# A change to a kernel

A Trainium2 kernel in Tile for eight cores. Each change is traced through the code before it is run; then its result is given, and at the end why.

## The inputs

From the reference program:

~~~python
kernel_name = 'mk_early_fusion_d1_tok_img1024_r4_c20d71'
~~~

The reference program's inputs, by name, type and shape, before any split over the cores:

~~~text
x: bfloat16 [64, 3, 112, 112]
txt: bfloat16 [64, 32, 256]
L0_tok_W1: bfloat16 [768, 256]
L0_tok_b1: bfloat16 [256]
L0_tok_W2: bfloat16 [256, 256]
L0_tok_b2: bfloat16 [256]
L0_attn_w_attn: bfloat16 [768, 256]
L0_attn_w_proj: bfloat16 [256, 256]
L0_ffn_ln1_w: bfloat16 [256]
L0_ffn_ln1_b: bfloat16 [256]
L0_ffn_ln2_w: bfloat16 [256]
L0_ffn_ln2_b: bfloat16 [256]
L0_ffn_attn_gate_w: bfloat16 [256, 8]
L0_ffn_q_w: bfloat16 [8, 256, 128]
L0_ffn_q_b: bfloat16 [8, 128]
L0_ffn_k_w: bfloat16 [256, 128]
L0_ffn_k_b: bfloat16 [128]
L0_ffn_v_w: bfloat16 [256, 128]
L0_ffn_v_b: bfloat16 [128]
L0_ffn_o_w: bfloat16 [8, 128, 256]
L0_ffn_o_b: bfloat16 [8, 256]
L0_ffn_rel_table: bfloat16 [129, 128]
L0_ffn_ff_gate_w: bfloat16 [256, 16]
L0_ffn_ff_w1: bfloat16 [16, 256, 128]
L0_ffn_ff_b1: bfloat16 [16, 128]
L0_ffn_ff_w2: bfloat16 [16, 128, 256]
L0_ffn_ff_b2: bfloat16 [16, 256]
~~~

## The kernel

This version passes the check below.

~~~python
from contextlib import nullcontext
import concourse.bass as bass
import concourse.tile as tile
from concourse import bass_isa, mybir
from concourse.masks import make_identity
BF = mybir.dt.bfloat16
F32 = mybir.dt.float32
AF = mybir.ActivationFunctionType
ALU = mybir.AluOpType
AX = mybir.AxisListType
NI = 8
T = 81
NT = NI * T
D = 256
P = 108
NTILE = NT // P
EPS = 1e-5
SHIFT = 56.0
RC_LO, RC_HI = 1e-36, 1e33
NPE = (5, 10)
ACT_E = (6, 8, 10, 12, 14)
EORD = tuple(range(16))
LAG = 2
PEG = (0, 1)
AHEAD = {("consts", 1): -200}
GRP = (((0, 3),), ((0, 2), (2, 1)))
def input_shard_spec():
    return {
        "x": (("core_a", "core_b", "hbm"), None, None, None),
        "txt": (("core_a", "core_b", "hbm"), None, None),
    }
def kernel(tc: tile.TileContext, ins: dict, outs: list) -> None:
    nc = tc.nc
    out = outs[0]
    W = {k: v for k, v in ins.items()}
    with (
        tc.tile_pool(name="const", bufs=1) as cp,
        tc.tile_pool(name="work", bufs=2) as wp,
        tc.tile_pool(name="psa", bufs=1, space=bass.MemoryType.PSUM) as ppa,
        tc.tile_pool(name="ps2", bufs=2, space=bass.MemoryType.PSUM) as pp2,
        tc.tile_pool(name="ps1", bufs=2, space=bass.MemoryType.PSUM) as pp1,
    ):
        ecm = tc.tile_pool(name="early", bufs=1)
        ep = ecm.__enter__()
        def ps_acc():
            return ppa.tile([128, 1024], F32, name="acc")
        def ps_up():
            return pp2.tile([128, 512], F32, name="up")
        half_now = [1]
        def ps_one(shape, dt=F32):
            return pp1.tile(shape, dt, name="one%d" % half_now[0])
        xs = ep.tile([112, 3, 8, 112], BF, name="xs")
        xap = ins["x"][:, :, :, :].rearrange("b c (gq py) w -> b gq c (py w)", py=8)
        for c in range(3):
            nc.sync.dma_start(out=xs[:, c].rearrange("p a w -> p (a w)"), in_=xap[:, :, c, :])
        nc.scalar.preload_act_table_set("natural_log_exp_and_others")
        w1 = ep.tile([128, 6, D], BF, name="w1")
        nc.sync.dma_start(out=w1[:], in_=W["L0_tok_W1"][:, :].rearrange("(kc p) d -> p kc d", p=128))
        warm = ep.tile([128, 512], BF, name="warm")
        nc.vector.memset(warm[:], 0.0)
        ident = cp.tile([128, 128], BF, name="ident")
        make_identity(nc, ident[:])
        wps = ps_one([128, 512])
        c01 = cp.tile([T, 4, T], BF, name="c01")
        nc.gpsimd.memset(c01[:], 1.0)
        nc.gpsimd.affine_select(out=c01[:], in_=c01[:], pattern=[[0, 4], [1, T]], compare_op=ALU.is_ge, fill=0.0, base=0, channel_multiplier=-1)
        mneg = cp.tile([128, 4, T], BF, name="mneg")
        nc.gpsimd.memset(mneg[:], 0.0)
        nc.gpsimd.affine_select(out=mneg[:T], in_=mneg[:T], pattern=[[0, 4], [1, T]], compare_op=ALU.is_ge, fill=-30000.0, base=0, channel_multiplier=-1)
        kk = ep.tile([T, 1], F32, name="kk")
        nc.gpsimd.iota(kk[:], pattern=[[0, 1]], base=1 - T, channel_multiplier=1, allow_small_or_imprecise_dtypes=True)
        wk = cp.tile([T, 16], F32, name="wk")
        for hd in range(16):
            nc.gpsimd.memset(wk[:, hd:hd + 1], 2.0 ** (-0.5 * (hd + 1)))
        nc.vector.tensor_scalar_mul(wk[:], wk[:], kk[:])
        for k in range(7):
            nc.tensor.matmul(wps[:], warm[:, 0:128], warm[:], start=True, stop=True)
        HORD = [8 * m + 2 * r + par for r in range(4) for m in range(2) for par in range(2)]
        last = nc.scalar.activation(wk[:], wk[:], AF.Exp)
        with tc.issue_after(last.ins):
            tsilu = nc.scalar.preload_act_table_set("silu_and_others")
        vrow = ep.tile([34, 128], BF, name="vrow")
        o = 0
        VOFF = {}
        for nm, n in (("L0_ffn_ln1_w", 2), ("L0_ffn_ln1_b", 2), ("L0_ffn_ln2_w", 2),
                      ("L0_ffn_ln2_b", 2), ("L0_ffn_q_b", 8), ("L0_ffn_k_b", 1), ("L0_ffn_v_b", 1), ("L0_ffn_ff_b1", 16)):
            VOFF[nm] = (o, n)
            o += n
        def load_vec(eng, nm):
            o, n = VOFF[nm]
            a = W[nm]
            eng.dma_start(out=vrow[o:o + n, :], in_=a[:, :] if len(a.shape) == 2 else a[:].rearrange("(n p) -> n p", p=128))
        b1row = ep.tile([2, 128], BF, name="b1row")
        nc.sync.dma_start(out=b1row[:], in_=W["L0_tok_b1"][:].rearrange("(n p) -> n p", p=128))
        w2 = ep.tile([128, 2, D], BF, name="w2")
        nc.sync.dma_start(out=w2[:], in_=W["L0_tok_W2"][:, :].rearrange("(kc p) d -> p kc d", p=128))
        txt = ep.tile([128, 2, D], BF, name="txt")
        nc.sync.dma_start(out=txt[:], in_=ins["txt"][:, :, :].rearrange("(a b) t d -> (b t) a d", a=2))
        b2 = ep.tile([128, D], BF, name="b2")
        nc.vector.memset(b2[:], 0.0)
        nc.sync.dma_start(out=b2[0:1, :], in_=W["L0_tok_b2"][:].rearrange("(o d) -> o d", o=1))
        wa = ep.tile([128, 6, D], BF, name="wa")
        nc.sync.dma_start(out=wa[:], in_=W["L0_attn_w_attn"][:, :].rearrange("(oc p) c -> p oc c", p=128))
        wpn = ep.tile([128, 2, D], BF, name="wpn")
        nc.sync.dma_start(out=wpn[:], in_=W["L0_attn_w_proj"][:, :].rearrange("(oc p) c -> p oc c", p=128))
        for nm in VOFF:
            load_vec(nc.gpsimd, nm)
        kw = cp.tile([128, 2, 128], BF, name="kw")
        nc.sync.dma_start(out=kw[:], in_=W["L0_ffn_k_w"][:, :].rearrange("(c p) h -> p c h", p=128))
        vw = cp.tile([128, 2, 128], BF, name="vw")
        nc.sync.dma_start(out=vw[:], in_=W["L0_ffn_v_w"][:, :].rearrange("(c p) h -> p c h", p=128))
        rt = ep.tile([128, 2, 128], BF, name="rt")
        nc.sync.dma_start(out=rt[:, 0, :], in_=W["L0_ffn_rel_table"][0:128, :])
        nc.sync.dma_start(out=rt[0:1, 1, :], in_=W["L0_ffn_rel_table"][128:129, :])
        agw = cp.tile([128, 2, 8], BF, name="agw")
        nc.sync.dma_start(out=agw[:], in_=W["L0_ffn_attn_gate_w"][:, :].rearrange("(c p) h -> p c h", p=128))
        qw = cp.tile([128, 8, 2, 128], BF, name="qw")
        nc.sync.dma_start(out=qw[:].rearrange("p e c h -> p (e c) h"), in_=W["L0_ffn_q_w"][:, :, :].rearrange("e (c p) h -> p (e c) h", p=128))
        ow = cp.tile([128, 8, D], BF, name="ow")
        nc.sync.dma_start(out=ow[:], in_=W["L0_ffn_o_w"][:, :, :].rearrange("e h d -> h e d"))
        ob = cp.tile([8, D], BF, name="ob")
        nc.sync.dma_start(out=ob[:], in_=W["L0_ffn_o_b"][:, :])
        fgw = cp.tile([128, 2, 16], BF, name="fgw")
        nc.sync.dma_start(out=fgw[:], in_=W["L0_ffn_ff_gate_w"][:, :].rearrange("(c p) h -> p c h", p=128))
        fb2 = cp.tile([16, D], BF, name="fb2")
        nc.sync.dma_start(out=fb2[:], in_=W["L0_ffn_ff_b2"][:, :])
        fw1 = cp.tile([128, 16, 2, 128], BF, name="fw1")
        nc.sync.dma_start(out=fw1[:].rearrange("p e c h -> p (e c) h"), in_=W["L0_ffn_ff_w1"][:, :, :].rearrange("e (c p) h -> p (e c) h", p=128))
        fw2 = cp.tile([128, 16, D], BF, name="fw2")
        nc.sync.dma_start(out=fw2[:], in_=W["L0_ffn_ff_w2"][:, :, :].rearrange("e h d -> h e d"))
        eps_t = cp.tile([128, 1], F32, name="eps_t")
        nc.vector.memset(eps_t[:], EPS)
        eps2_t = cp.tile([128, 1], F32, name="eps2_t")
        nc.vector.memset(eps2_t[:], EPS * EPS)
        shift_t = cp.tile([128, 1], F32, name="shift_t")
        nc.vector.memset(shift_t[:], -SHIFT)
        ones = cp.tile([128, 1], BF, name="ones")
        nc.vector.memset(ones[:], 1.0)
        pm = cp.tile([128, 2], F32, name="pm")
        nc.vector.reduce_sum(
            pm[:].rearrange("p (a o) -> p a o", o=1),
            ident[:].rearrange("p (b a r) -> p a b r", a=2, r=16), axis=AX.XY)
        Sel = ep.tile([128, 4 * T], BF, name="Sel")
        nc.vector.memset(Sel[:], 0.0)
        for i in range(4):
            nc.vector.tensor_copy(Sel[32 * i:32 * i + 32, i * T + 49:(i + 1) * T], ident[32 * i:32 * i + 32, 32 * i:32 * i + 32])
        imask = ep.tile([128, 4, T], BF, name="imask")
        nc.vector.memset(imask[:], 0.0)
        nc.vector.memset(imask[0:1, :, 0:49], 1.0)
        nc.vector.tensor_scalar_mul(pm[:], pm[:], 0.25)
        pT = ep.tile([128, 3, 784], BF, name="pT")
        xr = ep.tile([112, 3, 7, 8, 16], BF, name="xr")
        for c in range(3):
            nc.vector.tensor_copy(xr[:, c], xs[:, c].rearrange("p py (gw px) -> p gw py px", gw=7))
            tp = (ps_up() if c < 2 else ps_acc())[:].bitcast(BF)[:, 0:784].rearrange("p (gw q) -> p gw q", q=112)
            for gw in range(7):
                nc.tensor.transpose(tp[:, gw, :], xr[:, c, gw, :, :].rearrange("p a b -> p (a b)"), ident[:112, :112])
            nc.vector.tensor_copy(pT[:, c], tp.rearrange("p gw q -> p (gw q)"))
        b1T = ep.tile([128, 2], F32, name="b1T")
        tp = ps_one([128, 2], BF)
        nc.tensor.transpose(tp[:], b1row[:], ident[:2, :2])
        nc.vector.tensor_copy(b1T[:], tp[:])
        sT = ep.tile([128, 2, NI, T], BF, name="sT")
        nc.gpsimd.memset(sT[:, :, :, 49:], 0.0)
        half_now[0] = 0
        tps = [ps_one([128, 392]), ps_one([128, 392])]
        half_now[0] = 1
        for kc in range(6):
            for dh in range(2):
                nc.tensor.matmul(tps[dh][:], w1[:, kc, dh * 128:(dh + 1) * 128],
                                 pT[:, kc // 2].rearrange("p (n f) -> p f n", f=2)[:, kc % 2], start=(kc == 0), stop=(kc == 5))
        for b in range(0, NI, 4):
            for dh in range(2):
                with tc.issue_after(tsilu.ins):
                    last = nc.scalar.activation(
                        sT[:, dh, b:b + 4, 0:49].rearrange("p b (gh gw) -> p b gh gw", gw=7),
                        tps[dh][:].rearrange("p (gw b gh) -> p b gh gw", gw=7, b=8)[:, b:b + 4],
                        AF.Silu, bias=b1T[:, dh:dh + 1],
                    )
        with tc.issue_after(last.ins):
            tload = nc.scalar.preload_act_table_set("natural_log_exp_and_others")
        vT = cp.tile([128, 34], F32, name="vT")
        tp = ps_one([128, 34], BF)
        nc.tensor.transpose(tp[:], vrow[:], ident[:34, :34])
        nc.vector.tensor_copy(vT[:], tp[:])
        def vec(nm, i=0):
            return vT[:, VOFF[nm][0] + i:VOFF[nm][0] + i + 1]
        waT = cp.tile([128, 2, 768], BF, name="waT")
        wpT = cp.tile([128, 2, D], BF, name="wpT")
        def weights(_):
            for c in range(2):
                tp = ps_one([128, 768], BF)
                for oc in range(6):
                    nc.tensor.transpose(tp[:, oc * 128:(oc + 1) * 128], wa[:, oc, c * 128:(c + 1) * 128], ident[:])
                nc.scalar.copy(waT[:, c, :], tp[:])
            yield
        def weights2(_):
            tp = ps_one([128, 2, D], BF)
            for c in range(2):
                for oc in range(2):
                    nc.tensor.transpose(tp[:, c, oc * 128:(oc + 1) * 128], wpn[:, oc, c * 128:(c + 1) * 128], ident[:])
            nc.vector.tensor_copy(wpT[:], tp[:])
            yield
        SC = 128.0 ** -0.5
        R = cp.tile([128, 161 + 47], BF, name="R")
        rbe = cp.tile([128, 2], F32, name="rbe")
        vb16 = cp.tile([128, 17], BF, name="vb16")
        nb1 = cp.tile([128, 16], F32, name="nb1")
        def prep(_):
            tp = ps_one([128, 2, 128], BF)
            nc.tensor.transpose(tp[:, 0, :], rt[:, 0, :], ident[:])
            nc.tensor.transpose(tp[:, 1, 0:1], rt[0:1, 1, :], ident[0:1, 0:1])
            nc.vector.tensor_scalar_mul(rbe[:, 0:1], tp[:, 0, 0:1], SC)
            nc.vector.tensor_scalar_mul(rbe[:, 1:2], tp[:, 1, 0:1], SC)
            nc.vector.tensor_scalar_mul(R[:, 16:144], tp[:, 0, :], SC)
            nc.gpsimd.tensor_copy(R[:, 0:16], rbe[:, 0:1].to_broadcast([128, 16]))
            nc.gpsimd.tensor_copy(R[:, 144:208], rbe[:, 1:2].to_broadcast([128, 64]))
            o1 = VOFF["L0_ffn_ff_b1"][0]
            nc.gpsimd.tensor_copy(vb16[:, 0:16], vT[:, o1:o1 + 16])
            nc.gpsimd.tensor_copy(vb16[:, 16:17], vec("L0_ffn_v_b"))
            for e in ACT_E:
                nc.gpsimd.memset(vb16[:, e:e + 1], 0.0)
            nc.gpsimd.tensor_scalar_mul(nb1[:], vT[:, o1:o1 + 16], -1.0)
            yield
        Cm = cp.tile([8, D], BF, name="Cm")
        C2 = cp.tile([16, D], BF, name="C2")
        def consts(_):
            ps = ps_one([128, 2, 24])
            for dc in range(2):
                dsl = slice(dc * 128, (dc + 1) * 128)
                for e in range(8):
                    nc.tensor.matmul(ps[:, dc, e:e + 1], ow[:, e, dsl], vb16[:, 16:17], start=True, stop=True)
                for e in range(16):
                    nc.tensor.matmul(ps[:, dc, 8 + e:9 + e], fw2[:, e, dsl], vb16[:, e:e + 1], start=True, stop=True)
            cs = wp.tile([128, 2, 24], BF, name="cs", bufs=1)
            nc.vector.tensor_copy(cs[:], ps[:])
            yield
            for n, o, dst, add in ((8, 0, Cm, ob), (16, 8, C2, fb2)):
                tp = ps_one([n, 2, 128], BF)
                for dc in range(2):
                    nc.tensor.transpose(tp[:, dc, :], cs[:, dc, o:o + n], ident[:])
                nc.vector.tensor_tensor(dst[:], tp[:].rearrange("p a b -> p (a b)"), add[:], ALU.add)
            yield
        sTf = sT[:].rearrange("p c b t -> p c (b t)")
        h = cp.tile([P, NTILE, D], F32, name="h")
        h1 = cp.tile([P, NTILE, D], F32, name="h1")
        xT = cp.tile([128, 2, NT], BF, name="xT")
        Qm = cp.tile([128, 2, 2, NT], BF, name="Qm")
        kT = cp.tile([128, 2, NT], BF, name="kT")
        Vx = cp.tile([T, NI, 16, 17], BF, name="Vx")
        nc.gpsimd.tensor_copy(Vx[:, :, :, 16], wk[:].rearrange("p (o h) -> p o h", o=1).to_broadcast([T, NI, 16]))
        yT = cp.tile([128, 2, NT], BF, name="yT")
        x1T = cp.tile([128, 2, NT], BF, name="x1T")
        qT = cp.tile([128, 8, NT], BF, name="qT")
        k2T = cp.tile([128, 2, 372], BF, name="k2T")
        nc.gpsimd.memset(k2T[:, :, 324:], 0.0)
        V2 = cp.tile([128, NI, 128], BF, name="V2")
        PT2s = [cp.tile([128, 32 * T + 47], BF, name="PT2%d" % a) for a in range(2)]
        fbfs = [cp.tile([128, 32], BF, name="fbf%d" % a) for a in range(2)]
        G2s = [cp.tile([128, 3, 16], BF, name="G2%d" % a) for a in range(2)]
        for t in (V2, *PT2s, *fbfs, *G2s):
            nc.gpsimd.memset(t[64:128], 0.0)
        PTall = [[cp.tile([T, 16 * T + 47], BF, name="PT%d%d" % (a, k)) for k in range(3)] for a in range(2)]
        for t in PTall[0] + PTall[1]:
            nc.gpsimd.memset(t[:, 16 * T:], 0.0)
        for t in PT2s:
            nc.gpsimd.memset(t[0:64, 32 * T:], 0.0)
        ctT = cp.tile([128, 8, NT], BF, name="ctT")
        gT = cp.tile([8, NT], BF, name="gT")
        x2 = cp.tile([P, NTILE, D], F32, name="x2")
        hx = cp.tile([P, NTILE, D], F32, name="hx")
        x2T = cp.tile([128, 2, NT], BF, name="x2T")
        g2T = cp.tile([16, NT], BF, name="g2T")
        fins = {0: cp.tile([P, 3 * D], BF, name="fin0"), 3: cp.tile([P, 2 * D + 2], BF, name="fin3"), 5: cp.tile([P, D], BF, name="fin5")}
        nc.gpsimd.memset(fins[3][:, 2 * D:], 0.0)
        def bcast(dst, row):
            nc.sync.dma_start(out=dst, in_=row.to_broadcast([128, row.shape[1]]))
        class Norm:
            def __init__(self, ha, nm, sc=1.0, bias=None):
                self.nm, self.sc, self.bias = nm, sc, bias or eps_t
                self.mv = wp.tile([P, 3, 2], F32, name="mv" + nm)
                self.rs = wp.tile([P, 3], F32, name="rs" + nm)
            def tile(self, jj, src):
                st = wp.tile([P, 6], F32, name="st" + self.nm)
                nc.vector.bn_stats(st[:], src)
                nc.vector.bn_aggr(self.mv[:, jj, :], st[:])
                rsqrt(self.rs[:, jj:jj + 1], self.mv[:, jj, 1:2], self.nm, self.sc, self.bias)
        def rsqrt(dst, var, nm, sc=1.0, bias=None):
            ln = wp.tile([P, dst.shape[1]], F32, name="ln" + nm)
            nc.scalar.activation(ln[:], var, AF.Ln, bias=(bias or eps_t)[:P, :], scale=sc)
            nc.scalar.activation(dst, ln[:], AF.Exp, scale=-0.5)
        def to_T(srct, ha, norm, dstT, w=None, b=None, nm=""):
            tp = ps_one([128, 2, 324], BF)
            for jj in range(3):
                xb = wp.tile([P, D], BF, name="xb")
                nc.vector.tensor_scalar(xb[:], srct[:, ha * 3 + jj, :], norm.mv[:, jj, 0:1], norm.rs[:, jj:jj + 1], ALU.subtract, ALU.mult)
                for c in range(2):
                    nc.tensor.transpose(tp[:, c, jj * P:(jj + 1) * P], xb[:, c * 128:(c + 1) * 128], ident[:P, :P])
            sl = slice(ha * 324, (ha + 1) * 324)
            if w is None:
                nc.vector.tensor_copy(dstT[:, :, sl], tp[:])
            else:
                nc.vector.tensor_scalar(dstT[:, 0, sl], tp[:, 0, :], vec(w, 0), vec(b, 0), ALU.mult, ALU.add)
                nc.scalar.activation(dstT[:, 1, sl], tp[:, 1, :], AF.Identity, bias=vec(b, 1), scale=vec(w, 1))
        norms = {}
        def tok_out(ha):
            norms[ha] = Norm(ha, "a")
            for jj in range(3):
                j = ha * 3 + jj
                ps = ps_one([P, D])
                tl = slice(jj * P, (jj + 1) * P)
                nc.tensor.matmul(ps[:], Sel[:, tl], txt[:, ha, :], start=True, stop=False)
                nc.tensor.matmul(ps[:], imask[:].rearrange("o i t -> o (i t)")[:, tl], b2[:], start=False, stop=False)
                for c in range(2):
                    nc.tensor.matmul(ps[:], sTf[:, c, j * P:(j + 1) * P], w2[:, c, :], start=False, stop=(c == 1))
                nc.scalar.copy(h[:, j, :], ps[:])
                norms[ha].tile(jj, ps[:])
                yield
        def attn_qkv(ha):
            to_T(h, ha, norms[ha], xT)
            yield
            sl = slice(ha * 324, (ha + 1) * 324)
            for m in range(2):
                ps = ps_one([128, 324])
                for c in range(2):
                    nc.tensor.matmul(ps[:], waT[:, c, m * 128:(m + 1) * 128], xT[:, c, sl], start=(c == 0), stop=(c == 1))
                nc.scalar.activation(Qm[:, m, 0, sl], ps[:], AF.Copy, scale=pm[:, 0:1])
                nc.vector.tensor_scalar_mul(Qm[:, m, 1, sl], ps[:], pm[:, 1:2])
                ps = ps_up()[:, 0:324] if ha == 0 else ps_one([128, 324])[:]
                for c in range(2):
                    nc.tensor.matmul(ps, waT[:, c, 256 + m * 128:256 + (m + 1) * 128], xT[:, c, sl], start=(c == 0), stop=(c == 1))
                nc.vector.tensor_copy(kT[:, m, sl], ps)
                yield
        def attn_core(ha, safe=False):
            PTs = {}
            def mask_s(S, r):
                if r in PEG:
                    nc.tensor.matmul(S, ident[:], mneg[:].rearrange("p a q -> p (a q)"), start=True, stop=False, skip_group_check=True)
            def mask(PT, r):
                if r in PEG:
                    return
                P4 = PT[:, r * 324:(r + 1) * 324]
                if r == 0:
                    nc.vector.tensor_tensor(P4, P4, c01[:].rearrange("p a q -> p (a q)"), ALU.mult)
                else:
                    P4 = P4.rearrange("p (a q) -> p a q", a=4)
                    nc.gpsimd.affine_select(out=P4, in_=P4, pattern=[[0, 4], [1, T]], compare_op=ALU.is_ge, fill=0.0, base=0, channel_multiplier=-1)
            def exp_bias(r, S, PT):
                for b in range(4):
                    hd = HORD[r * 4 + b]
                    nc.vector.scalar_tensor_tensor(Sf[:, b * T:(b + 1) * T], distm[:], 2.0 ** (-0.5 * (hd + 1)), S[:, b * T:(b + 1) * T],
                                                   ALU.mult, ALU.add)
                exp_safe(PT[:, r * 324:(r + 1) * 324], 324)
            def scores(ii):
                s0 = (ha * 4 + ii) * T
                PT = PTs[ii] = PTall[ha][ii % 3]
                Ss = {2: ps_up(), 3: ps_up()}
                for r in (2, 3):
                    mask_s(Ss[r][:, 0:324], r)
                for m in range(2):
                    for r in (2, 3):
                        nc.tensor.matmul(Ss[r][:T, m * 162:(m + 1) * 162], kT[32 * r:32 * r + 32, m, s0:s0 + T],
                                         Qm[32 * r:32 * r + 32, m, :, s0:s0 + T], start=r not in PEG, stop=r not in PEG or m == 1,
                                         skip_group_check=True)
                for r in (2, 3):
                    if safe:
                        exp_bias(r, Ss[r][:T, 0:324], PT)
                        continue
                    nc.scalar.activation(PT[:, r * 324:(r + 1) * 324], Ss[r][:T, 0:324], AF.Exp)
                    mask(PT, r)
                S2 = ps_acc()
                for r in range(2):
                    mask_s(S2[:, 512 * r:512 * r + 324], r)
                for m in range(2):
                    for r in range(2):
                        o = 512 * r + 162 * m
                        nc.tensor.matmul(S2[:T, o:o + 162], kT[32 * r:32 * r + 32, m, s0:s0 + T],
                                         Qm[32 * r:32 * r + 32, m, :, s0:s0 + T], start=r not in PEG, stop=r not in PEG or m == 1,
                                         skip_group_check=True)
                if safe:
                    for r in range(2):
                        exp_bias(r, S2[:T, 512 * r:512 * r + 324], PT)
                else:
                    nc.scalar.activation(PT[:, 0:648].rearrange("p (a b) -> p a b", a=2),
                                         S2[:T, :].rearrange("p (a b) -> p a b", a=2)[:, :, 0:324], AF.Exp)
                    for r in range(2):
                        mask(PT, r)
            yb = wp.tile([T, 4, 16, 16], BF, name="yb")
            def values(ii):
                i = ha * 4 + ii
                PT = PTs[ii]
                yps = ps_one([128, 16, 17])
                for idx, hd in enumerate(HORD):
                    nc.tensor.matmul(yps[:, hd, :], PT[:, idx * T:idx * T + 128], Vx[:, i, hd, :], start=True, stop=True)
                rc = rcA[:, i, :]
                nc.vector.reciprocal(rc, yps[:T, :, 16])
                nc.vector.tensor_tensor(yb[:, ii], yps[:T, :, 0:16], rc.rearrange("p (a o) -> p a o", o=1).to_broadcast([T, 16, 16]), ALU.mult)
            def vproj(i2):
                ps = ps_one([128, 2, D])
                i0 = ha * 4 + i2 * 2
                for ii in range(2):
                    for c in range(2):
                        nc.tensor.matmul(ps[:T, ii, :], xT[:, c, (i0 + ii) * T:(i0 + ii + 1) * T], waT[:, c, 512:768], start=(c == 0), stop=(c == 1))
                pv = ps[:T].rearrange("p i (hh d) -> p i hh d", d=16)
                if safe:
                    nc.scalar.copy(Vx[:, i0:i0 + 2, :, 0:16], pv)
                    nc.vector.memset(Vx[:, i0:i0 + 2, :, 16:17], 1.0)
                else:
                    nc.vector.tensor_tensor(Vx[:, i0:i0 + 2, :, 0:16], pv,
                                            wk[:].rearrange("p (o h e) -> p o h e", o=1, e=1).to_broadcast([T, 2, 16, 16]), ALU.mult)
            scores(0)
            yield
            for ii in range(4):
                if ii < 3:
                    scores(ii + 1)
                    yield
                if ii < 2:
                    vproj(ii)
                    yield
                values(ii)
                yield
            tp = ps_one([128, 2, 4, 82], BF)
            for ii in range(4):
                for c in range(2):
                    nc.tensor.transpose(tp[:, c, ii, 0:T], yb[:, ii].rearrange("p a b -> p (a b)")[:, c * 128:(c + 1) * 128], ident[:T, :T])
            sl = slice(ha * 324, (ha + 1) * 324)
            nc.scalar.copy(yT[:, :, sl].rearrange("p c (i t) -> p c i t", t=T), tp[:, :, :, 0:T])
            norms[ha] = Norm(ha, "b", 1.0 + EPS, eps2_t)
            for jj in range(3):
                j = ha * 3 + jj
                ps = ps_one([P, D])
                for c in range(2):
                    nc.tensor.matmul(ps[:], yT[:, c, j * P:(j + 1) * P], wpT[:, c, :], start=(c == 0), stop=(c == 1))
                nc.vector.tensor_tensor(h1[:, j, :], ps[:], h[:, j, :], ALU.add)
                norms[ha].tile(jj, h1[:, j, :])
            yield
        def topk_gates(lg, n, a, E_, G, nm):
            m8 = wp.tile([n, a, 8], F32, name="m8" + nm)
            for k in range(a):
                nc.vector.max(out=m8[:, k, :], in_=lg[:, k, :])
            d = wp.tile([n, a, E_], F32, name="d" + nm)
            nc.vector.tensor_tensor(d[:], lg, m8[:, :, 0:1].to_broadcast([n, a, E_]), ALU.subtract)
            nc.scalar.activation(d[:], d[:], AF.Exp)
            mk = wp.tile([n, a, E_], F32, name="mk" + nm)
            nc.vector.tensor_tensor(mk[:], lg, m8[:, :, 1:2].to_broadcast([n, a, E_]), ALU.is_ge)
            nc.vector.tensor_tensor(mk[:], mk[:], d[:], ALU.mult)
            s = wp.tile([n, a], F32, name="s" + nm)
            nc.vector.reduce_sum(s[:], mk[:], axis=AX.X)
            nc.vector.reciprocal(s[:], s[:])
            nc.vector.tensor_tensor(G, mk[:], s[:].rearrange("p (a o) -> p a o", o=1).to_broadcast([n, a, E_]), ALU.mult)
        Gs = {}
        def moa_qkv(ha):
            mv = norms[ha].mv
            to_T(h1, ha, norms[ha], x1T, "L0_ffn_ln1_w", "L0_ffn_ln1_b")
            r1 = wp.tile([P, 3], F32, name="r1")
            rsqrt(r1[:], mv[:, :, 1], "b1")
            for jj in range(3):
                j = ha * 3 + jj
                nc.gpsimd.tensor_scalar(x2[:, j, :], h1[:, j, :], mv[:, jj, 0:1], r1[:, jj:jj + 1], ALU.subtract, ALU.mult)
            yield
            sl = slice(ha * 324, (ha + 1) * 324)
            ps = ps_one([128, 324])
            for c in range(2):
                nc.tensor.matmul(ps[:], kw[:, c, :], x1T[:, c, sl], start=(c == 0), stop=(c == 1))
            km = wp.tile([128, 4], F32, name="km")
            nc.vector.reduce_sum(km[:], ps[:].rearrange("p (i t) -> p i t", t=T), axis=AX.X)
            nc.vector.tensor_scalar_mul(km[:], km[:], -SC / T)
            nc.vector.scalar_tensor_tensor(k2T[:, ha, 0:324].rearrange("p (i t) -> p i t", t=T), ps[:].rearrange("p (i t) -> p i t", t=T), SC,
                                           km[:].rearrange("p (i o) -> p i o", o=1).to_broadcast([128, 4, T]), ALU.mult, ALU.add)
            yield
            for e in range(8):
                ps = ps_one([128, 324])
                for c in range(2):
                    nc.tensor.matmul(ps[:], qw[:, e, c, :], x1T[:, c, sl], start=(c == 0), stop=(c == 1))
                if e % 4 != 1:
                    nc.scalar.activation(qT[:, e, sl], ps[:], AF.Identity, bias=vec("L0_ffn_q_b", e))
                else:
                    nc.vector.tensor_scalar_add(qT[:, e, sl], ps[:], vec("L0_ffn_q_b", e))
                if e % 2:
                    yield
            lg = ps_one([128, 4, 8])
            for ii in range(4):
                i = ha * 4 + ii
                for c in range(2):
                    nc.tensor.matmul(lg[:T, ii, :], x1T[:, c, i * T:(i + 1) * T], agw[:, c, :], start=(c == 0), stop=(c == 1))
            G = Gs[ha] = wp.tile([T, 4, 8], F32, name="G")
            topk_gates(lg[:T], T, 4, 8, G[:], "g1")
            ps = ps_one([128, 4, 128])
            for ii in range(4):
                i = ha * 4 + ii
                for c in range(2):
                    nc.tensor.matmul(ps[:T, ii, :], x1T[:, c, i * T:(i + 1) * T], vw[:, c, :], start=(c == 0), stop=(c == 1))
            nc.scalar.copy(V2[:T, ha * 4:ha * 4 + 4, :], ps[:T])
            yield
        QB = [(0, 14), (14, 14), (28, 14), (42, 13), (55, 13), (68, 13)]
        def moa_core(ha, safe=False):
            G = Gs[ha]
            PT2 = PT2s[ha]
            qv = qT[:].rearrange("p e (i t) -> p e i t", t=T)
            sl = slice(ha * 324, (ha + 1) * 324)
            for q0, nb in QB:
                S = ps_one([128, 512])
                Sv = S[:, 0:32 * nb].rearrange("p (i e q) -> p i e q", i=4, e=8)
                for ii in range(4):
                    i = ha * 4 + ii
                    nc.tensor.matmul(Sv[:, ii], k2T[:, ha, ii * T:ii * T + 128], qv[:, :, i, q0:q0 + nb],
                                     start=(ii == 0), stop=False, skip_group_check=True)
                for q in range(nb):
                    st = 80 - (q0 + q)
                    nc.tensor.matmul(Sv[:, :, :, q], R[:, st:st + 128],
                                     qv[:, :, ha * 4:ha * 4 + 4, q0 + q].rearrange("p e i -> p i e"),
                                     start=False, stop=(q == nb - 1), skip_group_check=True)
                PTv = PT2[:T, 0:32 * T].rearrange("p (g q) -> p g q", q=T)[:, :, q0:q0 + nb]
                if safe:
                    nc.vector.tensor_copy(Sf[:, 0:32 * nb], S[:T, 0:32 * nb])
                    exp_safe(PTv, 32 * nb, lambda a: a.rearrange("p (g q) -> p g q", q=nb))
                else:
                    nc.scalar.activation(PTv, S[:T, 0:32 * nb].rearrange("p (g q) -> p g q", q=nb), AF.Exp, bias=shift_t[:T, :])
                yield
            sm = ps_one([128, 32])
            for j in range(32):
                nc.tensor.matmul(sm[:, j:j + 1], PT2[:, j * T:j * T + 128], ones[:], start=True, stop=True)
            nc.vector.reciprocal(rcB[:, ha, :], sm[:T, :])
            fbf = fbfs[ha]
            nc.vector.tensor_tensor(fbf[:T], rcB[:, ha, :], G[:].rearrange("p a e -> p (a e)"), ALU.mult)
            Gb = wp.tile([T, 4, 8], BF, name="Gb")
            nc.vector.tensor_copy(Gb[:], G[:])
            gtp = ps_one([8, 4, 82], BF)
            for ii in range(4):
                nc.tensor.transpose(gtp[:, ii, 0:T], Gb[:, ii, :], ident[:T, :T])
            nc.vector.tensor_copy(gT[:, sl].rearrange("p (i t) -> p i t", t=T), gtp[:, :, 0:T])
            yield
            for ii in range(4):
                i = ha * 4 + ii
                for g in range(2):
                    cx = ps_one([128, 324])
                    nc.tensor.matmul(cx[:], V2[:, i, :], PT2[:, (ii * 8 + g * 4) * T:(ii * 8 + g * 4 + 4) * T], start=True, stop=True)
                    fb = ps_up()
                    for b in range(4):
                        nc.tensor.matmul(fb[:, b * T:(b + 1) * T], fbf[:, ii * 8 + g * 4 + b:ii * 8 + g * 4 + b + 1].to_broadcast([128, 128]),
                                         ident[:, :T], start=True, stop=True)
                    fs = wp.tile([128, 324], BF, name="fs")
                    nc.scalar.copy(fs[:], fb[:, 0:324])
                    nc.vector.tensor_tensor(
                        ctT[:, g * 4:g * 4 + 4, i * T:(i + 1) * T],
                        cx[:].rearrange("p (e q) -> p e q", e=4),
                        fs[:].rearrange("p (e q) -> p e q", e=4), ALU.mult)
                yield
            norms[ha] = Norm(ha, "c")
            for jj in range(3):
                j = ha * 3 + jj
                ps = ps_one([P, D])
                tsl = slice(j * P, (j + 1) * P)
                nc.tensor.matmul(ps[:], gT[:, tsl], Cm[:], start=True, stop=False)
                for e in range(8):
                    nc.tensor.matmul(ps[:], ctT[:, e, tsl], ow[:, e, :], start=False, stop=(e == 7))
                nc.vector.tensor_tensor(x2[:, j, :], ps[:], x2[:, j, :], ALU.add)
                norms[ha].tile(jj, x2[:, j, :])
                nc.gpsimd.tensor_tensor(hx[:, j, :], x2[:, j, :], h1[:, j, :], ALU.add)
                yield
        def exp_safe(dst, n, view=lambda a: a):
            nc.gpsimd.partition_all_reduce(Mx[:, 0:n], Sf[:, 0:n], T, bass_isa.ReduceOp.max)
            nc.vector.tensor_tensor(Sf[:, 0:n], Sf[:, 0:n], Mx[:, 0:n], ALU.subtract)
            nc.vector.tensor_scalar_max(Sf[:, 0:n], Sf[:, 0:n], -150.0)
            nc.scalar.activation(dst, view(Sf[:, 0:n]), AF.Exp)
        gbcs = {}
        gbps = {}
        rows = [nc.dram_tensor("row%d" % a, [1, 16 * 324], BF)[:, :] for a in range(2)]
        def moe_gate(ha):
            to_T(x2, ha, norms[ha], x2T, "L0_ffn_ln2_w", "L0_ffn_ln2_b")
            sl = slice(ha * 324, (ha + 1) * 324)
            lg = ps_one([P, 3, 16])
            for jj in range(3):
                j = ha * 3 + jj
                for c in range(2):
                    nc.tensor.matmul(lg[:, jj, :], x2T[:, c, j * P:(j + 1) * P], fgw[:, c, :], start=(c == 0), stop=(c == 1))
            G2 = G2s[ha]
            topk_gates(lg[:], P, 3, 16, G2[:P], "g2")
            gtp = ps_one([16, 324], BF)
            for jj in range(3):
                nc.tensor.transpose(gtp[:, jj * P:(jj + 1) * P], G2[:P, jj, :], ident[:P, :P])
            nc.vector.tensor_copy(g2T[:, sl], gtp[:])
            grow = rows[ha]
            nc.sync.dma_start(out=grow, in_=g2T[:, sl])
            gbc = gbcs[ha] = wp.tile([128, 11, 324], BF, name="gbc")
            for e0, e1 in ((5, 8), (8, 12), (12, 16)) if ha == 0 else ((10, 16),):
                bcast(gbc[:, e0 - NPE[ha]:e1 - NPE[ha], :].rearrange("p e t -> p (e t)"), grow[:, e0 * 324:e1 * 324])
            for e in range(NPE[ha]):
                gb = ps_one([128, 324])
                for jj in range(3):
                    nc.tensor.matmul(gb[:, jj * P:(jj + 1) * P], G2[:, jj, e:e + 1].to_broadcast([128, 128]), ident[:, :P],
                                     start=True, stop=True)
                gp = gbps[ha, e] = wp.tile([128, 324], BF, name="gbp%d" % e, bufs=2 if e < 5 else 1)
                nc.scalar.copy(gp[:], gb[:])
            yield
        def moe(ha):
            gbc = gbcs[ha]
            banks = (0, -1)
            for t0, nt in GRP[ha]:
                acc = ps_acc() if ha == 0 else pp1.tile([128, 512], F32, name="one1")
                def av(jj):
                    return acc[:P, jj * D:(jj + 1) * D]
                h0, s0 = t0 * P, ha * 324 + t0 * P
                n = nt * P
                hTs = {}
                def up(e):
                    k = e % len(banks)
                    ps = (ps_up() if banks[k] < 0 else pp1.tile([128, 512], F32, name="one%d" % banks[k]))[:, 0:n]
                    for c in range(2):
                        nc.tensor.matmul(ps, fw1[:, e, c, :], x2T[:, c, s0:s0 + n], start=(c == 0), stop=(c == 1))
                    gate = gbps[ha, e][:, h0:h0 + n] if e < NPE[ha] else gbc[:, e - NPE[ha], h0:h0 + n]
                    hT = hTs[e] = wp.tile([128, 324], BF, name="hT", bufs=4)
                    if e in ACT_E:
                        hr = wp.tile([128, 324], BF, name="hr", bufs=4)
                        nc.scalar.activation(hr[:, 0:n], ps, AF.Relu, bias=vec("L0_ffn_ff_b1", e))
                        (nc.gpsimd if nt > 1 else nc.vector).tensor_tensor(hT[:, 0:n], hr[:, 0:n], gate, ALU.mult)
                    else:
                        nc.vector.scalar_tensor_tensor(hT[:, 0:n], ps, nb1[:, e:e + 1], gate, ALU.max, ALU.mult)
                def down(e):
                    for jj in range(nt):
                        nc.tensor.matmul(av(jj), hTs[e][:, jj * P:(jj + 1) * P], fw2[:, e, :], start=False, stop=(e == 15),
                                         skip_group_check=True)
                for jj in range(nt):
                    nc.tensor.matmul(av(jj), g2T[:, s0 + jj * P:s0 + (jj + 1) * P], C2[:], start=(jj % 2 == 0), stop=False,
                                     skip_group_check=True)
                for k in range(16 + LAG):
                    if k < 16:
                        up(EORD[k])
                    if k >= LAG:
                        down(EORD[k - LAG])
                    yield
                for jj in range(nt):
                    j = ha * 3 + t0 + jj
                    nc.vector.tensor_tensor(fins[ha * 3 + t0][:, jj * D:(jj + 1) * D], av(jj), hx[:, j, :], ALU.add)
                send((ha * 3 + t0, nt))
                yield
        flags = []
        ets = {}
        def check_sums():
            ok = wp.tile([T, 192], F32, name="ok")
            nc.vector.tensor_scalar(ok[:], rcs[:], RC_LO, None, ALU.is_gt)
            nc.vector.scalar_tensor_tensor(ok[:], rcs[:], RC_HI, ok[:], ALU.is_lt, ALU.mult)
            mn = wp.tile([T, 1], F32, name="mn")
            nc.vector.tensor_reduce(mn[:], ok[:], axis=AX.X, op=ALU.min)
            fl = fins[3][:, 2 * D:2 * D + 1]
            nc.vector.tensor_scalar(fl[:T], mn[:], -1.0, 1.0, ALU.mult, ALU.add)
        def global_flag():
            et = ets[3]
            sm = cp.tile([P, 1], F32, name="fsm")
            nc.vector.tensor_reduce(sm[:], et[:, :, 2 * D], axis=AX.X, op=ALU.add)
            smb = cp.tile([P, 1], BF, name="fsmb")
            nc.vector.tensor_copy(smb[:], sm[:])
            ps = ps_up()
            nc.tensor.matmul(ps[0:1, 0:1], smb[:], ones[:P, :], start=True, stop=True)
            fi = cp.tile([1, 1], mybir.dt.int32, name="fi")
            nc.vector.tensor_copy(fi[:], ps[0:1, 0:1])
            return nc.values_load(fi[:], min_val=0, max_val=8 * P)
        def send(*pieces):
            for j0, nj in pieces:
                if j0 not in ets:
                    ets[j0] = lp.tile([P, 8, fins[j0].shape[1]], BF, name="every%d" % j0)
            with tc.collective(replica_groups=[list(range(8))], shared_outs=[ets[j0][:] for j0, _ in pieces], sems=len(pieces)) as cc:
                for (j0, _), recv in zip(pieces, cc.sems):
                    cc.remote_dma_broadcast_einops(ets[j0][:], fins[j0][:], remote_sem=recv, repeat="R p f -> S p R f")
                for (j0, _), recv in zip(pieces, cc.sems):
                    cc.wait_inc(recv, 16, acquire=[ets[j0][:]])
            ov = out[:, :, :].rearrange("b t d -> (b t) d").rearrange("(r j p) d -> p r j d", r=8, p=P)
            for j0, nj in pieces:
                for jj in range(nj):
                    nc.sync.dma_start(out=ov[:, :, j0 + jj, :], in_=ets[j0][:, :, jj * D:(jj + 1) * D])
        def steps(fn, ha, **kw):
            g = fn(ha, **kw)
            done = False
            while not done:
                ahead = AHEAD.get((fn.__name__, ha), 0)
                with nc.named_scope("%s%d" % (fn.__name__, ha)), tc.high_priority(ahead) if ahead else nullcontext():
                    half_now[0] = ha
                    try:
                        next(g)
                    except StopIteration:
                        done = True
                if not done:
                    yield
        def run(*gens):
            gens = list(gens)
            while gens:
                for g in list(gens):
                    try:
                        next(g)
                    except StopIteration:
                        gens.remove(g)
        def seq(*pairs):
            for fn, ha in pairs:
                yield from steps(fn, ha)
        def later(n, g):
            for _ in range(n):
                yield
            yield from g
        rcs = cp.tile([T, 192], F32, name="rcs")
        rcA = rcs[:, 0:128].rearrange("p (i h) -> p i h", h=16)
        rcB = rcs[:, 128:192].rearrange("p (a h) -> p a h", h=32)
        run(seq((tok_out, 0), (weights, 1), (tok_out, 1), (weights2, 1)))
        half = (attn_core, moa_qkv, moa_core, moe_gate)
        run(seq(*[(f, 0) for f in (attn_qkv,) + half]), later(3, seq(*[(f, 1) for f in (attn_qkv, prep, consts) + half])))
        ecm.__exit__(None, None, None)
        lcm = tc.tile_pool(name="late", bufs=1, reuse_waits="tile")
        lp = lcm.__enter__()
        check_sums()
        run(steps(moe, 0), later(15, steps(moe, 1)))
        bad = global_flag()
        with tc.If(bad > 0):
            scr = wp.tile([128, 11, 324], BF, name="gbc")[:].rearrange("p e t -> p (e t)").bitcast(F32)[:T]
            Sf, Mx = scr[:, 0:512], scr[:, 512:1024]
            distm = cp.tile([T, T], F32, name="distm")
            nc.gpsimd.iota(distm[:], pattern=[[-1, T]], base=0, channel_multiplier=1, allow_small_or_imprecise_dtypes=True)
            nc.gpsimd.affine_select(out=distm[:], in_=distm[:], pattern=[[1, T]], compare_op=ALU.is_ge, fill=-1e30, base=0, channel_multiplier=-1)
            for ha in range(2):
                run(steps(attn_core, ha, safe=True))
                run(steps(moa_qkv, ha))
                run(steps(moa_core, ha, safe=True))
                run(steps(moe_gate, ha))
                run(steps(moe, ha))
        lcm.__exit__(None, None, None)
~~~

## The check

Each version is built for the chip and then run in the instruction-level simulator with its race detector on. The run must end, and the outputs must be finite and agree with the reference within bounds. A version can fail by a data race, a semaphore race, a deadlock, NaN or inf, wrong values, a read of memory that it has not written, or a refusal by the build. The simulator fills memory that was never written with NaN and refuses most reads of bytes that still belong to an earlier tile. Tile gives a tile its slot at its first write; tiles of one tag take their slots in the order in which the code first writes them, while other ready work may be reordered; a deadlock over slots is found when the kernel is built.

## Change 1, to the kernel above

~~~diff
--- before.py
+++ after.py
@@ -390,6 +390,8 @@
                 i = ha * 4 + ii
                 PT = PTs[ii]
                 yps = ps_one([128, 16, 17])
+                for _ in range(1):
+                    nc.tensor.matmul(yps[:].rearrange("p a b -> p (a b)"), ident[:], warm[:, 0:272], start=True, stop=True)
                 for idx, hd in enumerate(HORD):
                     nc.tensor.matmul(yps[:, hd, :], PT[:, idx * T:idx * T + 128], Vx[:, i, hd, :], start=True, stop=True)
                 rc = rcA[:, i, :]
~~~

### Trace

1. The diff has one hunk, inside `values(ii)` in `attn_core`. After `yps = ps_one([128, 16, 17])` it adds a loop of one trip, which issues one matmul into all of `yps` with `ident[:]` stationary and `warm[:, 0:272]` moving, `start=True, stop=True`. Touched: PSUM tags `one0`/`one1`, `ident` (pool `const`) and `warm` (pool `early`). No semaphore, tag or index changes.

2. Operand shapes. `yps` holds 16*17 = 272 fp32 per partition, 1088 bytes, inside one 2 KiB bank. The flattened output is [128, 272]. The stationary `ident[:]` is [128, 128] bf16 and the moving `warm[:, 0:272]` is [128, 272] bf16 out of [128, 512]. All 128 contraction partitions match and N = 272 is at most 512. The instruction is legal for TensorE.

3. Does the dummy product leak into the result? `warm` is set by `nc.vector.memset(warm[:], 0.0)`, so zeros land in `yps`. Then each of 16 head matmuls writes `yps[:, hd, :]` with `start=True`. The Trainium skill's PSUM page says a `first_mm` matmul clears the bits over the bank and quadrants and overwrites its own output. Trip 0 (`HORD[0]` = 0) overwrites columns 0 to 16, a middle trip (idx 8, hd 4) 68 to 84, and the last (idx 15, hd 15) 255 to 271. HORD covers all 16 heads, so no dummy value survives.

4. Is there a bank conflict or unordered write? Writer and overwriter are both TensorE, full 128 rows, same row tile; matmuls complete in program order by the skill's TensorE page. The previous user of the slot is released before the first write to `yps`, which is now the dummy matmul. `reciprocal` and the multiply read after the head matmuls on the same tile. This closes.

5. Lifetime of `warm` in the ordinary run. `ecm = tc.tile_pool(name="early", bufs=1)` owns it. `run(seq(...attn_core, 0...), later(3, ...))` traces `values` for ha = 0 and 1, four trips each, eight dummy matmuls. All come before `ecm.__exit__(None, None, None)`, so these eight reads are sound.

6. Are there other callers of `values`? Yes: in `with tc.If(bad > 0)`, `run(steps(attn_core, ha, safe=True))` traces `attn_core` twice more, eight further reads of `warm`. They come after `ecm.__exit__` and after `lp` is opened. The body of the If is traced at build time whatever `bad` is at run time.

7. Do the former operands of that path survive the exit? `ident`, `mneg`, `Vx`, `waT`, `wpT` and `xT` are all `cp.tile`, and `PTall` too. `Sf`, `Mx` and `distm` come from `wp` and `cp` inside the If. `warm` is the only early tile read there.

8. Who takes the bytes of `warm`? In order, `xs` is 3*8*112*2 = 5376 bytes per partition, `w1` is 6*256*2 = 3072, and `warm` is 1024, so in declaration order `warm` lies at 8448 to 9472. The late pool's `every0` is 8*768*2 = 12288 bytes, `every3` is 8*514*2 = 8224 and `every5` 8*256*2 = 4096. With `every0` first in that region it covers `warm`. Exact placement is chosen by the allocator and not printed.

9. What order results? A tile's release depends on all of its accessors, and the last accessors of `warm` are now inside the If. `every0` gets its slot at its first write, in `send((0, 3))`, which needs that release. The If comes after: its `moe(0)` sends into the same `ets[0]` again, and its condition `bad` is read from `ets[3]`, which is also late-pool memory. So `every0` waits for the release of `warm`, the release waits for the If, and the If waits for the earlier accesses to `every0`. That is a cycle.

10. Could it be met otherwise? If the exit released `warm` without those later reads, the read would hit bytes of `every0`, or the builder would reject a use after release. The printed lines do not show such a check. A mere run with `bad` = 0 would not execute the read, so only build-time tracing exposes it.

11. Weighing: the arithmetic and PSUM use are clean. The fault is the read of early-pool `warm` in the fallback after the pool closes; by the release rule it makes a slot cycle, expected at build as a deadlock, with a stale-tile read or a plain refusal as the lesser possibilities.

Verdict before the run: it deadlocks (chance of passing: 7 in 100).

### Result

The version deadlocked.

~~~text
concourse.bass_interp.DeadlockException: Deadlock detected!
Core 0, ins I-2063, BassTilePoolBoundary (release boundary of pool early) from kernel.py::707 deadlocked waiting for instruction I-3760, InstMatmult from kernel.py::394 to complete in instruction I-2063
Core 0, ins I-2063, BassTilePoolBoundary (release boundary of pool early) from kernel.py::707 deadlocked waiting for instruction I-3848, InstMatmult from kernel.py::394 to complete in instruction I-2063
Core 0, ins I-2063, BassTilePoolBoundary (release boundary of pool early) fr
~~~

## Trying a fix

Step 9 found it: I-2063, the release boundary of pool `early`, waits for I-3760 and I-3848, the added matmul at line 394, most likely as traced in the fallback of step 6. The message is cut in its fourth line. A repair must end reads of `warm` before `ecm.__exit__`.

~~~diff
--- before.py
+++ after.py
@@ -391,5 +391,5 @@
                 PT = PTs[ii]
                 yps = ps_one([128, 16, 17])
-                for _ in range(1):
+                for _ in range(0 if safe else 1):
                     nc.tensor.matmul(yps[:].rearrange("p a b -> p (a b)"), ident[:], warm[:, 0:272], start=True, stop=True)
                 for idx, hd in enumerate(HORD):
~~~

With `safe=True` the loop has no trip, so the fallback reads no early tile. The eight ordinary dummy matmuls stay, all traced before the exit, and their zeros are overwritten by the 16 head matmuls. No bytes or banks are added. The pool's release now also waits for the last `values` of half 1, which needs nothing from the late pool. A second hidden fault is the only risk, and it looks small. Chance of passing: 95 in 100.

The patched version passed the check.

The run confirms that the patch cures the fault for the check; the patched version was not run on a chip. It adds no ordering and gives up only the eight dummy matmuls of the fallback, keeping the ordinary eight. "A repair must end reads of `warm` before `ecm.__exit__`" is too strong: allocating `warm` from `cp`, which stays open past the If, is another place to mend, which this run does not test.

## Why change 1 failed

The deciding rule comes from the message: the release boundary belongs to the whole pool `early`, and it waits for accessors of the pool's tiles even when they are traced after the exit. The way back, from the If to the boundary, is not printed; it is read from `bad = global_flag()`, which reads `ets[3]` in late-pool memory. Before the change, the code traced after the exit read no early tile, so the boundary had nothing later to wait for. The patch takes out only the added matmuls traced in the fallback, so its pass bears out that the boundary was stuck on those, which the attempt called only "most likely".

On a chip. The build stops while the instructions are being ordered, so no program exists and nothing reaches a chip.

The trace in hindsight. The trace's forecast of a deadlock was right. Steps 6 and 7 decided it: the fallback traces `values` again after the exit, and `warm` is its one early tile. Step 9 names a narrower wait, "`every0` waits for the release of `warm`"; what is printed is the boundary of the whole pool waiting for the matmuls. Step 8's overlap of `every0` with `warm` rested on a guessed placement, which the printed boundary does not need. Step 10's doubt is settled: the failure was neither a stale read nor a refusal after release.

The patched version supports the conclusions of steps 2 to 4 in the simulator for the ordinary path, where the added matmul did no damage. In step 4, "full 128 rows" holds for the outputs only: the head matmuls contract over the 81 partitions of `PT` and `Vx`. All these operands start at partition 0, so the conclusion stands.

To carry over. When a generator that is traced again later, as in a fallback arm, gains a new operand, check that the operand's pool is still open at the last place where the generator is traced.
